# A change to a kernel

A Trainium2 kernel in raw Bass. Each change is traced through the code before it is run; then its result is given, and at the end why.

## The inputs

From the reference program:

~~~python
kernel_name = 'mk_early_fusion_d1_tok_img4096_r4_01d379'
~~~

The reference program's inputs, by name, type and shape:

~~~text
x: float32 [4, 128, 64, 2]
txt: float32 [4, 512, 1024]
L0_tok_log_dt: float32 [128]
L0_tok_B: float32 [128, 64, 2]
L0_tok_inv_A_real: float32 [128, 64]
L0_tok_A_imag: float32 [128, 64]
L0_attn_W_in: float32 [4096, 1024]
L0_attn_conv_w: float32 [2048, 4]
L0_attn_conv_b: float32 [2048]
L0_attn_Wx: float32 [96, 2048]
L0_attn_dt_ln_w: float32 [64]
L0_attn_b_ln_w: float32 [16]
L0_attn_c_ln_w: float32 [16]
L0_attn_Wdt: float32 [2048, 64]
L0_attn_dt_bias: float32 [2048]
L0_attn_A: float32 [2048, 16]
L0_attn_D_param: float32 [2048]
L0_attn_W_out: float32 [1024, 2048]
L0_ffn_A_w: float32 [512, 1024]
L0_ffn_B_w: float32 [1024, 512]
L0_ffn_Wq_w: float32 [16, 1024]
L0_ffn_keys: float32 [64, 16]
~~~

## The kernel

This version passes the check below. Parts that the changes do not touch are left out, as marked.

~~~python
import numpy as np
from contextlib import ExitStack
import concourse.bass as bass
from concourse import mybir
P = 128
F32 = mybir.dt.float32
ALU = mybir.AluOpType
ACT = mybir.ActivationFunctionType
AX = mybir.AxisListType.X
B = 4
HS, NS = 128, 64
L = 1024
KC = L // P
TOK = 640
TT = TOK // P
HALF = TOK // 2
D = 2048
DC = D // P
N = 16
R = 64
RBC = R + 2 * N
TAPS = 4
E = 64
RANK = 8
RD = 16
# ... lines 26 to 28 left out
NV = NA + NB1 + NB2
# ... lines 30 to 34 left out
LN_EPS = 1e-5
RMS_EPS = 1e-6
def tokens_part(nc, a, sem):
    with ExitStack() as ctx:
        sb = lambda name, shape: ctx.enter_context(nc.sbuf_tensor(name, shape, F32))
# ... lines 40 to 55 left out
        ps = [ctx.enter_context(nc.psum_tensor(f"t_ps{g}", [P, 8, 64], F32)) for g in range(8)]
        ld, dv, ac, mm, ev, st = (sem(f"t_{x}") for x in ("ld", "dv", "ac", "mm", "ev", "st"))
# ... lines 58 to 66 left out
        def _(sp):
# ... lines 68 to 84 left out
            for c in range(B):
                sp.dma_start(a["h_all"][c, P:TOK, :], a["txt"][c]).then_inc(st, 16)
# ... lines 87 to 91 left out
        def _(act):
            act.wait_ge(ld, 16 * 14)
            act.activation(small["dt"][:], ldt[:], ACT.Exp).then_inc(ac, 1)
            act.activation(small["are"][:], iar[:], ACT.Exp).then_inc(ac, 1)
            act.wait_ge(dv, marks_mag)
            act.activation(mag[:], mag[:], ACT.Exp).then_inc(ac, 1)
# ... lines 98 to 101 left out
        def _(dve):
# ... lines 103 to 128 left out
            lo, hi = slice(0, 64), slice(64, P)
            v2 = slice(NA + NB1, NV)
# ... lines 131 to 154 left out
            def complex_product(ore, oim, xr, xi, yr, yi):
                tt("p0", xr, yr, ALU.mult)
                tt("p1", xi, yi, ALU.mult)
                tt(ore, s["p0"][:], s["p1"][:], ALU.subtract)
                tt("p0", xr, yi, ALU.mult)
                tt("p1", xi, yr, ALU.mult)
                tt(oim, s["p0"][:], s["p1"][:], ALU.add)
            complex_product("mr", "mi", s["nr"][:], ni, s["inr"][:], s["ini"][:])
            complex_product("gr", "gi", br[:], bi[:], s["mr"][:], s["mi"][:])
            link(dve.tensor_scalar(s["gr"][:], s["gr"][:], 2.0, None, ALU.mult))
            link(dve.tensor_scalar(s["gb"][:], s["gi"][:], nsgn, 2.0, ALU.mult, ALU.mult))
            link(dve.tensor_scalar(s["gbn"][:], s["gb"][:], -1.0, None, ALU.mult))
            va = slice(0, NA)
            for dst, first, second, g2 in ((q_own, own, swp, "gb"), (q_swp, swp, own, "gbn")):
                link(dve.tensor_tensor(dst[:], first[:, :, va], over_v(s["gr"][:], NA), ALU.mult))
                link(dve.tensor_tensor(q_tmp[:], second[:, :, va], over_v(s[g2][:], NA), ALU.mult))
                link(dve.tensor_tensor(dst[:], dst[:], q_tmp[:], ALU.add))
            link(dve.tensor_scalar(ca[:].rearrange("p h c -> p c h"), cr[:], sgn, None, ALU.mult))
            link(dve.tensor_scalar(cb[:].rearrange("p h c -> p c h"), ci[:], -1.0, None, ALU.mult))
            shape = [P, HS, B, NA]
            wv = w[:].rearrange("p h (c x) -> p h c x", c=B)
            tmpw = tmp.rearrange("p h (c x) -> p h c x", c=B)
            link(dve.tensor_tensor(wv, q_own[:].unsqueeze(2).broadcast_to(shape),
                                   ca[:].unsqueeze(3).broadcast_to(shape), ALU.mult))
            link(dve.tensor_tensor(tmpw, q_swp[:].unsqueeze(2).broadcast_to(shape),
                                   cb[:].unsqueeze(3).broadcast_to(shape), ALU.mult))
            link(dve.tensor_tensor(w[:], w[:], tmp, ALU.add))
            marks["w"] = count[0]
            for g in range(8):
                dve.wait_ge(mm, g + 1)
                dve.tensor_copy(kout[:, 8 * g:8 * g + 8, :], ps[g][:]).then_inc(ev, 1)
        @block.tensor
        def _(pe):
            pe.wait_ge(dv, marks["w"])
            for g in range(8):
                for x in range(8):
                    for hh in range(2):
                        h = 64 * hh + 8 * g + x
                        last = pe.matmul(ps[g][64 * hh:64 * hh + 64, x, :], w[:, h, :], e2[:, h, :],
                                         start=True, stop=True)
# ... lines 195 to 201 stand in the diff
    return DMA * count + DMA
def over_chunks(eng, body):
    with eng.Fori(0, DC // 2 - 1) as c2:
        for place in range(2):
            body(2 * c2 + place, place, c2, False)
    for place in range(2):
        body(DC - 2 + place, place, DC // 2 - 1, place == 1)
def row(t, i):
    return t[bass.ds(i, 1)].squeeze(0)
def mixer_part(nc, a, sem):
    with ExitStack() as ctx:
        sb = lambda name, shape: ctx.enter_context(nc.sbuf_tensor(name, shape, F32))
        pair = lambda name: [sem(f"{name}{x}") for x in range(2)]
        b_bc, c_bc = sb("b_bc", [P, N, TOK]), sb("c_bc", [P, N, TOK])
# ... lines 216 to 222 stand in the diff
        u_y = sb("u_y", [P, 2, TOK])
        delta = sb("delta", [P, 2, TOK])
        du = sb("du", [P, 2, TOK])
        s_gate = sb("s_gate", [P, TOK])
        sp_tmp = sb("sp_tmp", [P, TOK])
        ssmT = sb("ssmT", [RBC, TOK])
        w_u = sb("w_u_sb", [P, 2, KC, P])
        w_g = sb("w_g_sb", [P, 2, KC, P])
        w_dt = sb("w_dt_sb", [R, 2, P])
        w_x = sb("w_x_sb", [P, DC * RBC])
        a_par = sb("a_par", [P, DC * N])
        conv_w = sb("conv_w_sb", [P, DC * TAPS])
        vec = sb("vec", [P, 3 * DC])
# ... lines 236 to 263 stand in the diff
                for s in counters:
                    pool.sem_inc(s, CREDIT)
                for s in (u_st, y_st):
                    pool.sem_inc(s, DMA)
        block = ctx.enter_context(nc.Block())
# ... lines 269 to 275 stand in the diff
                             (conv_b, a["conv_b"]), (dt_bias, a["dt_bias"]), (d_par, a["D"]),
                             (ident[:], a["ident"])):
                sp.dma_start(dst, src).then_inc(cst_ld, DMA)
# ... lines 279 to 295 stand in the diff
            def store_u(j):
                sp.wait_ge(u_act, done(j + 1))
                sp.dma_start(row(a["u_scr"], j), u_new[:]).then_inc(u_st, DMA)
            def store_y(b, c, place, i):
                sp.wait_ge(y_ok, done(i + 1))
                dst = a["y_scr"][TT * b:TT * b + TT, :, bass.ds(c, 1), :].squeeze(2).rearrange("t p k -> p t k")
                sp.dma_start(dst, u_y[:, place].rearrange("p (t k) -> p t k", t=TT)).then_inc(y_st, DMA)
            def broadcast_bc(b):
                sp.wait_ge(ssm_cp, done(2 * (b + 1)))
                sp.dma_start(a["bc_scr"][b], ssmT[R:RBC, :]).then_inc(bc_st, DMA)
                sp.wait_ge(bc_st, DMA * (b + 1))
                for g in range(4):
# ... lines 308 to 332 stand in the diff
                        load_slot(c + 1, 1 - place, i + 1)
                        if ahead:
# ... lines 335 to 362 stand in the diff
                act.activation(u_new[:], u_new[:], ACT.Silu).then_inc(u_act, 1)
            def softplus(step, c, place, i):
                bias = dt_bias[:, bass.ds(c, 1)]
                if step == 0:
                    act.wait_ge(dl_mm, done(i + 1))
                    act.wait_ge(du_ok, done(i - 1))
                    act.wait_ge(dl_add, done(i))
                    act.activation(v2(delta[:, place]), hv(g0), ACT.Relu, bias=bias).then_inc(dl_act, 1)
                    act.activation(v2(sp_tmp[:]), hv(g0), ACT.Abs, bias=bias).then_inc(dl_act, 1)
                elif step == 1:
                    act.wait_ge(dl_act, done(4 * i + 2))
                    act.activation(sp_tmp[:], sp_tmp[:], ACT.Exp, scale=-1.0).then_inc(dl_act, 1)
# ... lines 375 to 407 stand in the diff
                            act.wait_ge(dl_add, done(i + 1))
# ... lines 409 to 421 stand in the diff
            for b in range(B):
                def slot(c, place, c2, last, b=b):
                    i = c + DC * b
                    for n in range(N):
                        k = N * i + n
                        if n == 0:
# ... lines 428 to 450 stand in the diff
                    dve.wait_ge(u_tap, done(j + 1))
                else:
                    dve.wait_ge(u_conv, done(3 * j + s))
                lo = TAPS - 2 - s
                dve.scalar_tensor_tensor(out=u_new[:], in0=raw[:, lo:lo + TOK],
                                         scalar=conv_w[:, bass.ds(c * TAPS + TAPS - 2 - s, 1)], in1=u_new[:],
                                         op0=ALU.mult, op1=ALU.add).then_inc(u_conv, 1)
            def step_size(place, i, uses):
                dve.wait_ge(dl_act, done(4 * i + 4))
                dve.tensor_tensor(delta[:, place], delta[:, place], sp_tmp[:], ALU.add).then_inc(dl_add, 1)
# ... lines 461 to 487 stand in the diff
            dve.memset(consts[:, 2:3], 1.0).then_inc(setup, 1)
            dve.memset(inv_count[:, 0], 1.0 / R).then_inc(setup, 1)
            dve.memset(inv_count[:, 1:3], 1.0 / N).then_inc(setup, 1)
            dve.memset(zero[:], 0.0).then_inc(setup, 1)
            dve.memset(raw[:, 0:TAPS - 1], 0.0).then_inc(setup, 1)
            dve.wait_ge(cst_ld, DMA * 10)
            dve.wait_ge(setup, done(7))
            layer_norm(0)
            with dve.Fori(0, DC // 2) as c2:
# ... lines 497 to 536 stand in the diff
        def _(pe):
# ... lines 538 to 556 stand in the diff
                pe.wait_ge(u_act, done(j + 1))
                for t in range(TT):
# ... lines 559 to 565 stand in the diff
                    last = pe.transpose(g0[0:RBC, t // 4, P * (t % 4):P * (t % 4) + P], ssm[:, t, :], ident[:])
                last.then_inc(ssm_tr, 1)
            def step_product(place, i, uses):
                pe.wait_ge(wdt_ld[place], DMA * uses)
                for x in range(2):
                    last = pe.matmul(g0[:, x, 0:HALF], w_dt[:, place, :], ssmT[0:R, half(x)], start=True, stop=True)
                last.then_inc(dl_mm, 1)
            pe.wait_ge(cst_ld, DMA * 10)
            pe.wait_ge(setup, done(7))
# ... lines 575 to 624 stand in the diff
                        for x in range(2):
# ... lines 626 to 633 stand in the diff
    with ExitStack() as ctx:
        sb = lambda name, shape: ctx.enter_context(nc.sbuf_tensor(name, shape, F32))
        pair = lambda name: [sem(f"{name}{x}") for x in range(2)]
        w_out, w_a, w_b = sb("w_out_sb", [P, DC, L]), sb("w_a_sb", [P, KC, BN]), sb("w_b_sb", [P, MC, L])
        w_q, keys = sb("w_q_sb", [P, KC, RD]), sb("keys_sb", [RD, E])
        ident = sb("o_ident", [P, P])
        y_t = sb("y_t", [P, 2, DC, P])
        h = sb("o_h", [P, 2, L])
        xn = sb("o_xn", [P, L])
        xnT = sb("o_xnT", [P, KC, P])
        zg, zgT = sb("zg", [P, BN]), sb("zgT", [P, MC, P])
        qT = sb("qT", [RD, P])
        score, left, ex = sb("score", [P, E]), sb("left", [P, 2, E]), sb("ex", [P, E])
        top = sb("top", [P, 2, 8])
        carrier = sb("carrier", [P, 5])
        scal = sb("scal", [P, 4])
        stats, mv, eps = sb("o_stats", [P, 2, 6]), sb("o_mv", [P, 4]), sb("o_eps", [P, 1])
        psum = lambda name, shape: ctx.enter_context(nc.psum_tensor(name, shape, F32))
        o_ps, t_ps, f_ps = psum("o_ps", [P, L]), psum("t_ps", [P, L]), psum("f_ps", [P, L])
        z_ps, s_ps = psum("z_ps", [P, BN]), psum("s_ps", [P, 512])
        ld, y_ld, h_ld, out_st = sem("o_ld"), pair("y_ld"), pair("h_ld"), pair("out_st")
        names = ("o_setup o_mm h2_half h2_ok o_bn o_stat o_sqrt o_rstd xn_ok xt_mm xt_cp q_mm q_cp z_mm s_mm "
                 "carried sel sel_r sel_exp zg_ok zt_mm zt_cp f_mm out_ok").split()
        counters = [sem(n) for n in names]
        (o_setup, o_mm, h2_half, h2_ok, o_bn, o_stat, o_sqrt, o_rstd, xn_ok, xt_mm, xt_cp, q_mm, q_cp, z_mm, s_mm,
         carried, sel, sel_r, sel_exp, zg_ok, zt_mm, zt_cp, f_mm, out_ok) = counters
        with nc.Block() as credits:
            @credits.gpsimd
            def _(pool):
                for s in counters:
                    pool.sem_inc(s, CREDIT)
                for s in out_st:
                    pool.sem_inc(s, DMA)
        block = ctx.enter_context(nc.Block())
        SEL = 9
        def over_tiles(eng, body):
            with eng.Fori(0, TILES // 2 - 1) as q2:
# ... lines 671 to 675 left out
        def _(sp):
            for dst, src in ((w_out[:], a["w_out"]), (w_a[:], a["w_a"]), (w_b[:], a["w_b"]),
                             (w_q[:], a["w_q"]), (keys[:], a["keysT"]), (ident[:], a["ident"])):
                sp.dma_start(dst, src).then_inc(ld, DMA)
            def load(q, place):
                sp.wait_ge(o_mm, done(q - 1))
                sp.dma_start(y_t[:, place], row(a["y_scr"], q)).then_inc(y_ld[place], DMA)
            def load_h(q, place, uses):
                sp.wait_ge(out_st[place], stored(uses))
                sp.dma_start(h[:, place], row(a["h_rows"], q)).then_inc(h_ld[place], DMA)
            load(0, 0)
            load_h(0, 0, 0)
            def tile(q, place, q2, last):
# ... lines 689 to 692 left out
                sp.dma_start(row(a["out"], q), h[:, place]).then_inc(out_st[place], DMA)
            over_tiles(sp, tile)
            for s in out_st:
                sp.wait_ge(s, stored(TILES // 2))
        @block.tensor
        def _(pe):
            def project(q, place, uses):
                pe.wait_ge(y_ld[place], DMA * uses)
                pe.wait_ge(h2_ok, done(q))
                for c in range(DC):
                    for x in range(2):
                        last = pe.matmul(o_ps[:, 512 * x:512 * x + 512], y_t[:, place, c, :], w_out[:, c, 512 * x:512 * x + 512],
                                         start=(c == 0), stop=(c == DC - 1))
                last.then_inc(o_mm, 1)
            pe.wait_ge(ld, DMA * 6)
            project(0, 0, 1)
            def tile(q, place, q2, last):
                pe.wait_ge(xn_ok, done(q + 1))
                pe.wait_ge(zt_cp, done(q))
                for m in range(KC):
                    mm = pe.transpose(t_ps[:, P * m:P * m + P], xn[:, P * m:P * m + P], ident[:])
                mm.then_inc(xt_mm, 1)
                pe.wait_ge(xt_cp, done(q + 1))
                for m in range(KC):
                    mm = pe.matmul(s_ps[0:RD, 0:P], w_q[:, m, :], xnT[:, m, :], start=(m == 0), stop=(m == KC - 1))
                mm.then_inc(q_mm, 1)
                pe.wait_ge(zg_ok, done(q))
                for m in range(KC):
                    mm = pe.matmul(z_ps[:], xnT[:, m, :], w_a[:, m, :], start=(m == 0), stop=(m == KC - 1))
                mm.then_inc(z_mm, 1)
# ... lines 723 to 727 left out
                for m in range(MC):
                    mm = pe.transpose(t_ps[:, P * m:P * m + P], zg[:, P * m:P * m + P], ident[:])
                mm.then_inc(zt_mm, 1)
                pe.wait_ge(zt_cp, done(q + 1))
                pe.wait_ge(out_ok, done(q))
                for m in range(MC):
                    for x in range(2):
                        mm = pe.matmul(f_ps[:, 512 * x:512 * x + 512], zgT[:, m, :], w_b[:, m, 512 * x:512 * x + 512],
                                       start=(m == 0), stop=(m == MC - 1))
                mm.then_inc(f_mm, 1)
            over_tiles(pe, tile)
        @block.scalar
        def _(act):
            def deviation(q):
                act.wait_ge(o_stat, done(q + 1))
                act.activation(mv[:, 2:3], mv[:, 1:2], ACT.Sqrt, bias=eps[:]).then_inc(o_sqrt, 1)
            act.wait_ge(o_setup, done(1))
            deviation(0)
            def tile(q, place, q2, last):
                act.wait_ge(xt_mm, done(q + 1))
                act.wait_ge(z_mm, done(q))
                act.copy(xnT[:].rearrange("p k t -> p (k t)"), t_ps[:]).then_inc(xt_cp, 1)
                act.wait_ge(q_mm, done(q + 1))
                act.copy(qT[:], s_ps[0:RD, 0:P]).then_inc(q_cp, 1)
                act.wait_ge(sel, done(SEL * q + 3))
                act.activation(ex[:], score[:], ACT.Exp, bias=scal[:, 0:1]).then_inc(sel_exp, 1)
# ... lines 754 to 757 left out
                act.copy(zgT[:].rearrange("p m t -> p (m t)"), t_ps[:, 0:BN]).then_inc(zt_cp, 1)
            over_tiles(act, tile)
        @block.vector
        def _(dve):
            def front(q, place, uses):
                dve.wait_ge(o_mm, done(q + 1))
                dve.wait_ge(h_ld[place], DMA * uses)
                dve.tensor_tensor(h[:, place], h[:, place], o_ps[:], ALU.add).then_inc(h2_ok, 1)
                dve.wait_ge(h2_ok, done(q + 1))
                for x in range(2):
                    dve.bn_stats(stats[:, x], h[:, place, 512 * x:512 * x + 512]).then_inc(o_bn, 1)
                dve.wait_ge(o_bn, done(2 * q + 2))
                dve.tensor_copy(carrier[:, 0:1], stats[:, 0, 0:1]).then_inc(carried, 1)
                dve.bn_aggr(mv[:, 0:2], stats[:].rearrange("p x s -> p (x s)")).then_inc(o_stat, 1)
                dve.wait_ge(o_sqrt, done(q + 1))
                dve.reciprocal(mv[:, 3:4], mv[:, 2:3]).then_inc(o_rstd, 1)
                dve.wait_ge(o_rstd, done(q + 1))
                dve.wait_ge(xt_mm, done(q))
                dve.tensor_scalar(xn[:], h[:, place], mv[:, 0:1], mv[:, 3:4], ALU.subtract, ALU.mult).then_inc(xn_ok, 1)
            dve.memset(eps[:], LN_EPS).then_inc(o_setup, 1)
            front(0, 0, 1)
            def tile(q, place, q2, last):
                at = q * SEL
                def link(step, ins):
                    ins.then_inc(sel, 1)
                    dve.wait_ge(sel, done(at + step))
# ... lines 784 to 797 left out
                dve.tensor_reduce(scal[:, 1:2], ex[:], AX, ALU.add).then_inc(sel, 1)
                dve.wait_ge(sel, done(at + 9))
                dve.reciprocal(scal[:, 2:3], scal[:, 1:2]).then_inc(sel_r, 1)
# ... lines 801 to 805 left out
                dve.tensor_tensor(zg[:].rearrange("p (e r) -> p e r", e=E), z_ps[:].rearrange("p (e r) -> p e r", e=E),
                                  ex[:].unsqueeze(2).broadcast_to([P, E, RANK]), ALU.mult).then_inc(zg_ok, 1)
# ... lines 808 to 810 left out
                dve.tensor_tensor(h[:, place], h[:, place], f_ps[:], ALU.add).then_inc(out_ok, 1)
            over_tiles(dve, tile)
def build(nc, a):
    with ExitStack() as ctx:
        sem = lambda name: ctx.enter_context(nc.semaphore(name))
        tokens_part(nc, a, sem)
        mixer_part(nc, a, sem)
        output_part(nc, a, sem)
# ... lines 819 to 868 left out
~~~

## The check

Each version is built for the chip and then run in the instruction-level simulator with its race detector on. The run must end, and the outputs must be finite and agree with the reference within bounds. A version can fail by a data race, a semaphore race, a deadlock, NaN or inf, wrong values, a read of memory that it has not written, or a refusal by the build. The simulator fills memory that was never written with NaN and refuses most reads of bytes that still belong to an earlier tile. The race detector takes semaphore waits and drains, with what follows from them, as order. Queue order serves between TensorE's matmuls and transposes, except in the row-tile case below; on another engine it does not order a compute instruction's write after an earlier compute instruction's read, whatever the distance. It also counts as data races, when nothing orders them, two engines on one PSUM bank and 32-partition quadrant, reads included; two matmuls from different row tiles of one tiling mode into one bank and quadrant; and two Pool instructions in which different Q7 cores both read or both write the same 16 partitions, the cores being counted from each operand's start partition. A wait on an engine's compute instruction covers its earlier compute instructions. Most reads of SBUF or PSUM bytes last written under another tensor's name are refused, padding included.

## Change 1, to the kernel above

~~~diff
--- before.py
+++ after.py
@@ -195,7 +195,8 @@
                 last.then_inc(mm, 1)
 CREDIT = 4
 DMA = 16
-RING_A, RING_U, RING_H, RING_C = 4, 2, 2, 2
+RING_A, RING_U, RING_C = 4, 2, 2
+SHARE = 4
 def done(count):
     return count + CREDIT
 def stored(count):
@@ -216,7 +217,6 @@
         xnT = sb("xnT", [P, 2, KC, TOK])
         decay = sb("decay", [P, RING_A, TOK])
         drive = sb("drive", [P, RING_U, TOK])
-        state = sb("state", [P, RING_H, TOK])
         prod = sb("prod", [P, RING_C, TOK])
         u_new = sb("u_new", [P, TOK])
         raw = sb("raw", [P, TAPS - 1 + TOK])
@@ -236,28 +236,32 @@
         conv_b, dt_bias, d_par = (vec[:, DC * x:DC * x + DC] for x in range(3))
         ln_w = sb("ln_w", [P, RBC])
         ident = sb("ident_sb", [P, P])
-        h_t = sb("h_t", [P, L])
-        stats = sb("stats", [P, 2, 6])
+        h_t = sb("h_t", [P, 2, L])
+        stats = sb("stats", [P, 2, 2, 6])
         mv = sb("mv", [P, 4])
         ssm = sb("ssm", [P, TT, RBC])
         ssm_ms = sb("ssm_ms", [P, 3, TT])
+        ssm_r = sb("ssm_r", [P, 3, TT])
+        ssm_t = sb("ssm_t", [P, 3, TT])
         inv_count = sb("inv_count", [P, 3, TT])
         consts = sb("consts", [P, 3])
         zero = sb("zero", [1, TT * RBC])
         bank_pair = lambda name: ctx.enter_context(nc.psum_tensor(name, [P, 2, 512], F32))
-        y_ps, g0, g1 = bank_pair("y_ps"), bank_pair("g0"), bank_pair("g1")
+        y_ps, g0, state_ps = bank_pair("y_ps"), bank_pair("g0"), bank_pair("state_ps")
+        state = state_ps[:].rearrange("p x t -> p (x t)")[:, 0:TOK]
+        g1 = ctx.enter_context(nc.psum_tensor("g1", [P, 512], F32))
         ssm_ps = ctx.enter_context(nc.psum_tensor("ssm_ps", [P, 512], F32))
-        cst_ld, ht_ld, bc_st = sem("cst_ld"), sem("ht_ld"), sem("bc_st")
+        cst_ld, ht_ld, bc_st = sem("cst_ld"), pair("ht_ld"), sem("bc_st")
         wu_ld, wg_ld, wdt_ld, uy_ld = pair("wu_ld"), pair("wg_ld"), pair("wdt_ld"), pair("uy_ld")
         bc_ld = [sem(f"bc_ld{g}") for g in range(4)]
         u_st, y_st = sem("u_st"), sem("y_st")
-        names = ("setup ln_bn ln_stat ln_sqrt ln_rstd ln_xn ln_tr ln_cp u_mm u_raw u_tap u_conv u_act wx_mm "
-                 "rms_dve rms_sqrt ssm_tr ssm_cp dl_mm dl_act dl_add du_ok g_mm g_act "
-                 "exp_ok drive_ok scan_ok prod_ok sum_ok y_half y_ok").split()
+        names = ("setup ln_bn ln_stat ln_root ln_newton ln_xn ln_tr ln_cp u_mm u_raw u_tap u_conv u_act wx_mm "
+                 "rms_dve rms_root ssm_tr ssm_cp dl_mm dl_act dl_add du_ok g_mm g_act "
+                 "exp_ok drive_ok drive_own scan_ok prod_ok sum_ok y_half y_ok").split()
         counters = [sem(n) for n in names]
-        (setup, ln_bn, ln_stat, ln_sqrt, ln_rstd, ln_xn, ln_tr, ln_cp, u_mm, u_raw, u_tap, u_conv, u_act, wx_mm,
-         rms_dve, rms_sqrt, ssm_tr, ssm_cp, dl_mm, dl_act, dl_add, du_ok, g_mm, g_act,
-         exp_ok, drive_ok, scan_ok, prod_ok, sum_ok, y_half, y_ok) = counters
+        (setup, ln_bn, ln_stat, ln_root, ln_newton, ln_xn, ln_tr, ln_cp, u_mm, u_raw, u_tap, u_conv, u_act, wx_mm,
+         rms_dve, rms_root, ssm_tr, ssm_cp, dl_mm, dl_act, dl_add, du_ok, g_mm, g_act,
+         exp_ok, drive_ok, drive_own, scan_ok, prod_ok, sum_ok, y_half, y_ok) = counters
         with nc.Block() as credits:
             @credits.gpsimd
             def _(pool):
@@ -269,7 +273,12 @@
         v2 = lambda t: t.rearrange("p (x t) -> p x t", x=2)
         hv = lambda t: t[:, :, 0:HALF]
         half = lambda x: slice(HALF * x, HALF * x + HALF)
-        RMS_STEPS = 11
+        RMS_STEPS = 14
+        first_banks = (g0, y_ps)
+        def pool_drives(i, n):
+            return (N - N // SHARE) * i + n + 1 - (n + 1) // SHARE
+        def own_drives(i, n):
+            return N // SHARE * i + (n + 1) // SHARE
         @block.sync
         def _(sp):
             for dst, src in ((w_x[:], a["w_x"]), (a_par[:], a["A"]), (conv_w[:], a["conv_w"]),
@@ -279,17 +288,13 @@
             for x, name in enumerate(("dt_ln", "b_ln", "c_ln")):
                 lo, hi = (0, R, R + N, RBC)[x:x + 2]
                 sp.dma_start(ln_w[:, lo:hi], a[name].partition_broadcast(P)).then_inc(cst_ld, DMA)
-            def load_h(b):
-                for t in range(TT):
-                    sp.wait_ge(ln_tr, done(TT * b + t))
-                    sp.dma_start(h_t[:], a["h_all"][b, P * t:P * t + P, :]).then_inc(ht_ld, DMA)
             def load_wu(c, place, j):
                 sp.wait_ge(u_mm, done(j - 1))
                 sp.dma_start(w_u[:, place], row(a["w_u"], c)).then_inc(wu_ld[place], DMA)
             def load_slot(c, place, i):
                 sp.wait_ge(dl_mm, done(i - 1))
                 sp.dma_start(w_dt[:, place], row(a["w_dt"], c)).then_inc(wdt_ld[place], DMA)
-                sp.wait_ge(g_mm, done(i - 1))
+                sp.wait_ge(g_mm, done(2 * i - 2))
                 sp.dma_start(w_g[:, place], row(a["w_g"], c)).then_inc(wg_ld[place], DMA)
                 sp.wait_ge(y_st, stored(i - 1))
                 sp.dma_start(u_y[:, place], row(a["u_scr"], i)).then_inc(uy_ld[place], DMA)
@@ -308,25 +313,26 @@
                     lo, hi = 4 * g, 4 * g + 4
                     k = N * (DC * b - 1) + hi
                     if b:
-                        sp.wait_ge(drive_ok, done(k))
+                        sp.wait_ge(drive_ok, done(pool_drives(DC * b - 1, hi - 1)))
                         sp.wait_ge(prod_ok, done(k))
                     sp.dma_start(b_bc[:, lo:hi, :], a["bc_scr"][b, lo:hi, :].partition_broadcast(P)).then_inc(bc_ld[g], DMA)
                     sp.dma_start(c_bc[:, lo:hi, :],
                                  a["bc_scr"][b, N + lo:N + hi, :].partition_broadcast(P)).then_inc(bc_ld[g], DMA)
-            load_h(0)
-            with sp.Fori(0, DC // 2) as c2:
+            load_wu(0, 0, 0)
+            load_wu(1, 1, 1)
+            with sp.Fori(0, DC // 2 - 1) as c2:
                 for place in range(2):
                     c = 2 * c2 + place
-                    load_wu(c, place, c)
+                    load_wu(c + 2, place, c + 2)
                     store_u(c)
+            for c in range(DC - 2, DC):
+                store_u(c)
+            sp.wait_ge(u_st, stored(DC))
+            load_slot(0, 0, 0)
+            load_wu(0, 0, DC)
+            broadcast_bc(0)
             for b in range(B):
-                broadcast_bc(b)
-                sp.wait_ge(u_st, stored(DC * (b + 1)))
-                load_slot(0, 0, DC * b)
                 ahead = b + 1 < B
-                if ahead:
-                    load_h(b + 1)
-                    load_wu(0, 0, DC * (b + 1))
                 def slot(c, place, c2, last, b=b, ahead=ahead):
                     i = c + DC * b
                     if not last:
@@ -335,28 +341,45 @@
                             load_wu(c + 1, 1 - place, i + DC + 1)
                     if ahead:
                         store_u(i + DC)
+                    if ahead and last:
+                        sp.wait_ge(u_st, stored(DC * (b + 2)))
+                        load_slot(0, 0, DC * (b + 1))
+                        if b + 2 < B:
+                            load_wu(0, 0, DC * (b + 2))
+                        broadcast_bc(b + 1)
                     store_y(b, c, place, i)
                 over_chunks(sp, slot)
             sp.wait_ge(y_st, stored(DC * B))
         @block.scalar
         def _(act):
+            def load_h(b, t):
+                act.wait_ge(ln_tr, done(TT * b + t - 1))
+                act.dma_start(h_t[:, (TT * b + t) % 2], a["h_all"][b, P * t:P * t + P, :]).then_inc(ht_ld[(TT * b + t) % 2], DMA)
+            def root(k):
+                act.wait_ge(ln_stat, done(k + 1))
+                act.activation(mv[:, 3:4], mv[:, 1:2], ACT.Ln, bias=consts[:, 0:1]).then_inc(ln_root, 1)
+                act.wait_ge(ln_root, done(2 * k + 1))
+                act.activation(mv[:, 2:3], mv[:, 3:4], ACT.Exp, scale=-0.5).then_inc(ln_root, 1)
             def layer_norm(b):
+                load_h(b, 0)
+                load_h(b, 1)
+                root(TT * b)
                 for t in range(TT):
                     k = TT * b + t
-                    act.wait_ge(ln_stat, done(k + 1))
-                    act.activation(mv[:, 2:3], mv[:, 1:2], ACT.Sqrt, bias=consts[:, 0:1]).then_inc(ln_sqrt, 1)
+                    if t + 1 < TT:
+                        root(k + 1)
                     act.wait_ge(ln_tr, done(k + 1))
-                    if t == 0 and b > 1:
-                        act.wait_ge(g_mm, done(DC * (b - 1)))
                     act.copy(xnT[:, b % 2, :, P * t:P * t + P],
-                             g0[:].rearrange("p x (k t) -> p (x k) t", t=P)).then_inc(ln_cp, 1)
-            def u_out(c, j):
+                             first_banks[k % 2][:].rearrange("p x (k t) -> p (x k) t", t=P)).then_inc(ln_cp, 1)
+                    if t + 2 < TT:
+                        load_h(b, t + 2)
+            def u_out(c, j, bank):
                 act.wait_ge(u_mm, done(j + 1))
                 act.wait_ge(u_conv, done(3 * j))
-                act.copy(v2(raw[:, TAPS - 1:]), hv(g0)).then_inc(u_raw, 1)
+                act.copy(v2(raw[:, TAPS - 1:]), hv(bank)).then_inc(u_raw, 1)
                 act.wait_ge(wx_mm, done(j))
                 act.wait_ge(u_st, stored(j))
-                act.activation(v2(u_new[:]), hv(g0), ACT.Identity, bias=conv_b[:, bass.ds(c, 1)],
+                act.activation(v2(u_new[:]), hv(bank), ACT.Identity, bias=conv_b[:, bass.ds(c, 1)],
                                scale=conv_w[:, bass.ds(c * TAPS + TAPS - 1, 1)]).then_inc(u_tap, 1)
             def u_silu(j):
                 act.wait_ge(u_conv, done(3 * j + 3))
@@ -375,33 +398,38 @@
                 else:
                     act.wait_ge(dl_act, done(4 * i + 3))
                     act.activation(sp_tmp[:], sp_tmp[:], ACT.Ln, bias=consts[:, 2:3]).then_inc(dl_act, 1)
-            def gate(i):
-                act.wait_ge(g_mm, done(i + 1))
+            def gate(x, i):
+                act.wait_ge(g_mm, done(2 * i + x + 1))
                 act.wait_ge(y_ok, done(i))
-                act.activation(v2(s_gate[:]), hv(g1), ACT.Silu).then_inc(g_act, 1)
-            def ssm_finish(b):
+                act.activation(s_gate[:, half(x)], g1[:, 0:HALF], ACT.Silu).then_inc(g_act, 1)
+            def ssm_root(b):
                 act.wait_ge(rms_dve, done(RMS_STEPS * b + 6))
-                act.activation(ssm_ms[:], ssm_ms[:], ACT.Sqrt, bias=consts[:, 1:2]).then_inc(rms_sqrt, 1)
+                act.activation(ssm_t[:], ssm_ms[:], ACT.Ln, bias=consts[:, 1:2]).then_inc(rms_root, 1)
+                act.wait_ge(rms_root, done(2 * b + 1))
+                act.activation(ssm_r[:], ssm_t[:], ACT.Exp, scale=-0.5).then_inc(rms_root, 1)
+            def ssm_out(b):
                 act.wait_ge(ssm_tr, done(b + 1))
                 act.copy(ssmT[:, 0:4 * P], g0[0:RBC, 0, :]).then_inc(ssm_cp, 1)
                 act.copy(ssmT[:, 4 * P:], g0[0:RBC, 1, 0:P]).then_inc(ssm_cp, 1)
-            act.wait_ge(setup, done(3))
+            act.wait_ge(setup, done(7))
             act.wait_ge(cst_ld, DMA * 10)
             layer_norm(0)
             with act.Fori(0, DC // 2) as c2:
                 for place in range(2):
                     c = 2 * c2 + place
-                    u_out(c, c)
+                    u_out(c, c, first_banks[place])
                     u_silu(c)
+            ssm_root(0)
+            ssm_out(0)
             for b in range(B):
                 ahead = b + 1 < B
-                ssm_finish(b)
                 for step in range(3):
                     softplus(step, 0, 0, DC * b)
                 if ahead:
                     layer_norm(b + 1)
                 def slot(c, place, c2, last, b=b, ahead=ahead):
                     i = c + DC * b
+                    finish = ahead and last
                     for n in range(N):
                         k = N * i + n
                         if n == 0:
@@ -409,13 +437,20 @@
                         act.wait_ge(scan_ok, done(k - RING_A + 1))
                         act.activation(decay[:, n % RING_A], delta[:, place], ACT.Exp,
                                        scale=a_par[:, bass.ds(c * N + n, 1)]).then_inc(exp_ok, 1)
-                        if n == 9 and ahead:
-                            u_out(c, i + DC)
+                        if n == (8 if finish else 11) and ahead:
+                            u_out(c, i + DC, g0)
+                        if n == 12 and finish:
+                            u_silu(i + DC)
+                        if n == 15 and finish:
+                            ssm_root(b + 1)
                         if n >= 13 and not last:
                             softplus(n - 13, c + 1, 1 - place, i + 1)
-                    if ahead:
+                    gate(0, i)
+                    if ahead and not finish:
                         u_silu(i + DC)
-                    gate(i)
+                    gate(1, i)
+                    if finish:
+                        ssm_out(b + 1)
                 over_chunks(act, slot)
         @block.gpsimd
         def _(pool):
@@ -428,23 +463,43 @@
                             pool.wait_ge(du_ok, done(i + 1))
                         if n % 4 == 0:
                             pool.wait_ge(bc_ld[n // 4], 2 * DMA * (b + 1))
+                        if n % SHARE == SHARE - 1:
+                            continue
                         pool.wait_ge(scan_ok, done(k - RING_U + 1))
                         pool.tensor_tensor(drive[:, n % RING_U], du[:, place], b_bc[:, n], ALU.mult).then_inc(drive_ok, 1)
                 over_chunks(pool, slot)
         @block.vector
         def _(dve):
+            def newton(v, r, t, eps, counter, at):
+                dve.scalar_tensor_tensor(out=t, in0=v, scalar=eps, in1=r, op0=ALU.add, op1=ALU.mult).then_inc(counter, 1)
+                dve.wait_ge(counter, done(at + 1))
+                dve.tensor_tensor(t, t, r, ALU.mult).then_inc(counter, 1)
+                dve.wait_ge(counter, done(at + 2))
+                dve.tensor_scalar(t, t, -0.5, 1.5, ALU.mult, ALU.add).then_inc(counter, 1)
+                dve.wait_ge(counter, done(at + 3))
+                dve.tensor_tensor(r, r, t, ALU.mult).then_inc(counter, 1)
+                dve.wait_ge(counter, done(at + 4))
+            def moments(k):
+                dve.wait_ge(ht_ld[k % 2], DMA * (k // 2 + 1))
+                for x in range(2):
+                    dve.bn_stats(stats[:, k % 2, x], h_t[:, k % 2, 512 * x:512 * x + 512]).then_inc(ln_bn, 1)
+            def gather(k):
+                dve.wait_ge(ln_bn, done(2 * k + 2))
+                dve.wait_ge(ln_xn, done(k))
+                dve.bn_aggr(mv[:, 0:2], stats[:, k % 2].rearrange("p x s -> p (x s)")).then_inc(ln_stat, 1)
             def layer_norm(b):
-                for t in range(TT):
-                    k = TT * b + t
-                    dve.wait_ge(ht_ld, DMA * (k + 1))
-                    for x in range(2):
-                        dve.bn_stats(stats[:, x], h_t[:, 512 * x:512 * x + 512]).then_inc(ln_bn, 1)
-                    dve.wait_ge(ln_bn, done(2 * k + 2))
-                    dve.bn_aggr(mv[:, 0:2], stats[:].rearrange("p x s -> p (x s)")).then_inc(ln_stat, 1)
-                    dve.wait_ge(ln_sqrt, done(k + 1))
-                    dve.reciprocal(mv[:, 3:4], mv[:, 2:3]).then_inc(ln_rstd, 1)
-                    dve.wait_ge(ln_rstd, done(k + 1))
-                    dve.tensor_scalar(h_t[:], h_t[:], mv[:, 0:1], mv[:, 3:4], ALU.subtract, ALU.mult).then_inc(ln_xn, 1)
+                moments(TT * b)
+                gather(TT * b)
+                for k in range(TT * b, TT * b + TT):
+                    more = k + 1 < TT * b + TT
+                    if more:
+                        moments(k + 1)
+                    dve.wait_ge(ln_root, done(2 * k + 2))
+                    newton(mv[:, 1:2], mv[:, 2:3], mv[:, 3:4], LN_EPS, ln_newton, 4 * k)
+                    dve.tensor_scalar(h_t[:, k % 2], h_t[:, k % 2], mv[:, 0:1], mv[:, 2:3],
+                                      ALU.subtract, ALU.mult).then_inc(ln_xn, 1)
+                    if more:
+                        gather(k + 1)
             def conv(s, c, j):
                 if s == 0:
                     dve.wait_ge(u_raw, done(j + 1))
@@ -461,27 +516,28 @@
                 dve.wait_ge(dl_add, done(i + 1))
                 dve.wait_ge(uy_ld[place], DMA * uses)
                 dve.tensor_tensor(du[:, place], delta[:, place], u_y[:, place], ALU.mult).then_inc(du_ok, 1)
-            def ssm_finish(b):
+            parts = ((0, R), (R, R + N), (R + N, RBC))
+            def ssm_squares(b):
                 at = RMS_STEPS * b
                 dve.wait_ge(wx_mm, done(DC * (b + 1)))
                 dve.tensor_copy(ssm[:].rearrange("p t r -> p (t r)"), ssm_ps[:, 0:TT * RBC]).then_inc(rms_dve, 1)
                 dve.wait_ge(rms_dve, done(at + 1))
                 dve.wait_ge(ln_tr, done(TT * (b + 1)))
-                sq = h_t[:, 0:TT * RBC].rearrange("p (t r) -> p t r", r=RBC)
+                sq = h_t[:, 0, 0:TT * RBC].rearrange("p (t r) -> p t r", r=RBC)
                 dve.tensor_tensor(sq, ssm[:], ssm[:], ALU.mult).then_inc(rms_dve, 1)
                 dve.wait_ge(rms_dve, done(at + 2))
-                parts = ((0, R), (R, R + N), (R + N, RBC))
                 for x, (lo, hi) in enumerate(parts):
                     dve.tensor_reduce(ssm_ms[:, x], sq[:, :, lo:hi], AX, ALU.add).then_inc(rms_dve, 1)
                 dve.wait_ge(rms_dve, done(at + 5))
                 dve.tensor_tensor(ssm_ms[:], ssm_ms[:], inv_count[:], ALU.mult).then_inc(rms_dve, 1)
-                dve.wait_ge(rms_sqrt, done(b + 1))
-                dve.reciprocal(ssm_ms[:], ssm_ms[:]).then_inc(rms_dve, 1)
-                dve.wait_ge(rms_dve, done(at + 7))
+            def ssm_scale(b):
+                at = RMS_STEPS * b
+                dve.wait_ge(rms_root, done(2 * b + 2))
+                newton(ssm_ms[:], ssm_r[:], ssm_t[:], RMS_EPS, rms_dve, at + 6)
                 for x, (lo, hi) in enumerate(parts):
                     dve.tensor_tensor(ssm[:, :, lo:hi], ssm[:, :, lo:hi],
-                                      ssm_ms[:, x].unsqueeze(2).broadcast_to([P, TT, hi - lo]), ALU.mult).then_inc(rms_dve, 1)
-                dve.wait_ge(rms_dve, done(at + 10))
+                                      ssm_r[:, x].unsqueeze(2).broadcast_to([P, TT, hi - lo]), ALU.mult).then_inc(rms_dve, 1)
+                dve.wait_ge(rms_dve, done(at + 13))
                 dve.tensor_tensor(ssm[:], ssm[:], ln_w[:].unsqueeze(1).broadcast_to([P, TT, RBC]), ALU.mult).then_inc(rms_dve, 1)
             dve.memset(consts[:, 0:1], LN_EPS).then_inc(setup, 1)
             dve.memset(consts[:, 1:2], RMS_EPS).then_inc(setup, 1)
@@ -497,40 +553,46 @@
                 for place in range(2):
                     for s in range(TAPS - 1):
                         conv(s, 2 * c2 + place, 2 * c2 + place)
+            ssm_squares(0)
+            ssm_scale(0)
             for b in range(B):
                 ahead = b + 1 < B
-                ssm_finish(b)
                 step_size(0, DC * b, DC // 2 * b + 1)
                 if ahead:
                     layer_norm(b + 1)
                 def slot(c, place, c2, last, b=b, ahead=ahead):
                     i = c + DC * b
-                    def product(n):
+                    finish = ahead and last
+                    for n in range(N):
                         k = N * i + n
+                        s0 = n - (6 if finish else 9)
+                        if 0 <= s0 < 3 and ahead:
+                            conv(s0, c, i + DC)
+                        if n == 12 and finish:
+                            ssm_squares(b + 1)
+                        if n == 14 and finish:
+                            ssm_scale(b + 1)
+                        if n == 14 and not last:
+                            step_size(1 - place, i + 1, c2 + (DC // 2 * b + 1 + place))
+                        if n % 4 == 0:
+                            dve.wait_ge(bc_ld[n // 4], 2 * DMA * (b + 1))
+                        if n % SHARE == SHARE - 1:
+                            dve.tensor_tensor(drive[:, n % RING_U], du[:, place], b_bc[:, n], ALU.mult).then_inc(drive_own, 1)
+                            dve.wait_ge(drive_own, done(own_drives(i, n)))
+                        else:
+                            dve.wait_ge(drive_ok, done(pool_drives(i, n)))
+                        dve.wait_ge(exp_ok, done(k + 1))
+                        dve.wait_ge(prod_ok, done(k))
+                        dve.tensor_tensor_scan(state, decay[:, n % RING_A], drive[:, n % RING_U], 0.0,
+                                               ALU.mult, ALU.add).then_inc(scan_ok, 1)
                         dve.wait_ge(scan_ok, done(k + 1))
                         dve.wait_ge(sum_ok, done(k - RING_C + 1))
-                        dve.tensor_tensor(prod[:, n % RING_C], state[:, n % RING_H], c_bc[:, n], ALU.mult).then_inc(prod_ok, 1)
-                    for n in range(N):
-                        k = N * i + n
-                        if n in (8, 9, 10) and ahead:
-                            conv(n - 8, c, i + DC)
-                        if n % 4 == 0:
-                            dve.wait_ge(bc_ld[n // 4], 2 * DMA * (b + 1))
-                        dve.wait_ge(exp_ok, done(k + 1))
-                        dve.wait_ge(drive_ok, done(k + 1))
-                        dve.wait_ge(prod_ok, done(k - RING_H + 1))
-                        dve.tensor_tensor_scan(state[:, n % RING_H], decay[:, n % RING_A], drive[:, n % RING_U], 0.0,
-                                               ALU.mult, ALU.add).then_inc(scan_ok, 1)
-                        if n:
-                            product(n - 1)
-                    product(N - 1)
-                    if not last:
-                        step_size(1 - place, i + 1, (DC // 2 * b + 1 + c2) if place == 0 else (DC // 2 * b + 2 + c2))
+                        dve.tensor_tensor(prod[:, n % RING_C], state, c_bc[:, n], ALU.mult).then_inc(prod_ok, 1)
                     dve.wait_ge(sum_ok, done(N * i + N))
                     dve.scalar_tensor_tensor(out=v2(u_y[:, place]), in0=v2(u_y[:, place]), scalar=d_par[:, bass.ds(c, 1)],
                                              in1=hv(y_ps), op0=ALU.mult, op1=ALU.add).then_inc(y_half, 1)
                     dve.wait_ge(y_half, done(i + 1))
-                    dve.wait_ge(g_act, done(i + 1))
+                    dve.wait_ge(g_act, done(2 * i + 2))
                     dve.tensor_tensor(u_y[:, place], u_y[:, place], s_gate[:], ALU.mult).then_inc(y_ok, 1)
                 over_chunks(dve, slot)
         @block.tensor
@@ -538,19 +600,33 @@
             def layer_norm(b):
                 for t in range(TT):
                     k = TT * b + t
+                    bank = first_banks[k % 2]
                     pe.wait_ge(ln_xn, done(k + 1))
-                    pe.wait_ge(ln_cp, done(k))
+                    pe.wait_ge(ln_cp, done(k - 1))
                     if t == 0 and b:
                         pe.wait_ge(dl_act, done(4 * DC * (b - 1) + 4))
+                        pe.wait_ge(y_half, done(DC * (b - 1)))
                     for m in range(KC):
-                        last = pe.transpose(g0[:, m // 4, P * (m % 4):P * (m % 4) + P], h_t[:, P * m:P * m + P], ident[:])
+                        last = pe.transpose(bank[:, m // 4, P * (m % 4):P * (m % 4) + P], h_t[:, k % 2, P * m:P * m + P], ident[:])
                     last.then_inc(ln_tr, 1)
-            def u_step(m, c, place, j, xn):
+            def u_step(m, place, bank, xn):
                 for x in range(2):
-                    last = pe.matmul(g0[:, x, 0:HALF], w_u[:, place, m, :], xnT[:, xn, m, half(x)],
+                    last = pe.matmul(bank[:, x, 0:HALF], w_u[:, place, m, :], xnT[:, xn, m, half(x)],
                                      start=(m == 0), stop=(m == KC - 1))
                 if m == KC - 1:
                     last.then_inc(u_mm, 1)
+            def u_first(place, c, uses):
+                pe.wait_ge(wu_ld[place], DMA * uses)
+                pe.wait_ge(u_tap, done(c - 1))
+                for m in range(KC):
+                    u_step(m, place, first_banks[place], 0)
+            def gate_step(s, place, xn):
+                x = s // (KC // 2)
+                for m in (2 * s % KC, 2 * s % KC + 1):
+                    last = pe.matmul(g1[:, 0:HALF], w_g[:, place, m, :], xnT[:, xn, m, half(x)],
+                                     start=(m == 0), stop=(m == KC - 1))
+                if m == KC - 1:
+                    last.then_inc(g_mm, 1)
             def clear_ssm():
                 pe.matmul(ssm_ps[:, 0:TT * RBC], zero[0:1, 0:P], zero[:], start=True, stop=False, skip_group_check=True)
             def wx(c, j):
@@ -559,7 +635,7 @@
                     last = pe.matmul(ssm_ps[:, RBC * t:RBC * t + RBC], u_new[:, P * t:P * t + P], w_x[:, bass.ds(c * RBC, RBC)],
                                      start=False, stop=False, skip_group_check=True)
                 last.then_inc(wx_mm, 1)
-            def ssm_finish(b):
+            def ssm_transpose(b):
                 pe.wait_ge(rms_dve, done(RMS_STEPS * (b + 1)))
                 pe.wait_ge(u_tap, done(DC * (b + 1)))
                 for t in range(TT):
@@ -575,50 +651,53 @@
             layer_norm(0)
             clear_ssm()
             pe.wait_ge(ln_cp, done(TT))
-            with pe.Fori(0, DC // 2) as c2:
+            u_first(0, 0, 1)
+            with pe.Fori(0, DC // 2 - 1) as c2:
                 for place in range(2):
-                    c = 2 * c2 + place
-                    pe.wait_ge(wu_ld[place], DMA * (c2 + 1))
-                    pe.wait_ge(u_tap, done(c))
-                    for m in range(KC):
-                        u_step(m, c, place, c, 0)
-                    wx(c, c)
+                    u_first(1 - place, 2 * c2 + place + 1, c2 + 1 + place)
+                    wx(2 * c2 + place, 2 * c2 + place)
+            u_first(1, DC - 1, DC // 2)
+            wx(DC - 2, DC - 2)
+            wx(DC - 1, DC - 1)
+            ssm_transpose(0)
             for b in range(B):
                 ahead = b + 1 < B
-                ssm_finish(b)
                 pe.wait_ge(ssm_cp, done(2 * (b + 1)))
                 step_product(0, DC * b, DC // 2 * b + 1)
                 if ahead:
                     layer_norm(b + 1)
+                    pe.wait_ge(rms_dve, done(RMS_STEPS * b + 1))
                     clear_ssm()
                     pe.wait_ge(ln_cp, done(TT * (b + 2)))
                 def slot(c, place, c2, last, b=b, ahead=ahead):
                     i = c + DC * b
                     j = i + DC
+                    finish = ahead and last
                     for n in range(N):
                         k = N * i + n
                         if n == 0 and ahead:
-                            pe.wait_ge(wu_ld[place], DMA * (DC // 2 * (b + 1) + c2 + 1))
+                            pe.wait_ge(wu_ld[place], DMA * (c2 + (DC // 2 * (b + 1) + 1)))
                             pe.wait_ge(dl_act, done(4 * i + 4))
-                        if n < 4 and ahead:
-                            u_step(2 * n, c, place, j, (b + 1) % 2)
-                            u_step(2 * n + 1, c, place, j, (b + 1) % 2)
-                        if n == 4:
-                            pe.wait_ge(wg_ld[place], DMA * (DC // 2 * b + c2 + 1))
-                            pe.wait_ge(g_act, done(i))
-                        if 4 <= n < 4 + KC:
-                            m = n - 4
-                            for x in range(2):
-                                mm = pe.matmul(g1[:, x, 0:HALF], w_g[:, place, m, :], xnT[:, b % 2, m, half(x)],
-                                               start=(m == 0), stop=(m == KC - 1))
-                            if m == KC - 1:
-                                mm.then_inc(g_mm, 1)
+                        if ahead:
+                            for m in ((2 * n, 2 * n + 1) if finish else (0, 1) if n == 0 else (n + 1,)):
+                                if m < KC:
+                                    u_step(m, place, g0, (b + 1) % 2)
+                        g = n - (4 if finish else 7)
+                        if g == 0:
+                            pe.wait_ge(wg_ld[place], DMA * (c2 + (DC // 2 * b + 1)))
+                            pe.wait_ge(g_act, done(2 * i))
+                        if g == KC // 2:
+                            pe.wait_ge(g_act, done(2 * i + 1))
+                        if 0 <= g < KC:
+                            gate_step(g, place, b % 2)
                         if n == 9 and not last:
                             if ahead:
                                 pe.wait_ge(u_tap, done(j + 1))
                             else:
                                 pe.wait_ge(dl_act, done(4 * i + 4))
-                            step_product(1 - place, i + 1, (DC // 2 * b + 1 + c2) if place == 0 else (DC // 2 * b + 2 + c2))
+                            step_product(1 - place, i + 1, c2 + (DC // 2 * b + 1 + place))
+                        if ahead and n == (11 if finish else 15):
+                            wx(c, j)
                         if n == 0:
                             pe.wait_ge(y_half, done(i))
                         pe.wait_ge(prod_ok, done(k + 1))
@@ -626,8 +705,8 @@
                             mm = pe.matmul(y_ps[:, x, 0:HALF], ident[:], prod[:, n % RING_C, half(x)],
                                            start=(n == 0), stop=(n == N - 1))
                         mm.then_inc(sum_ok, 1)
-                    if ahead:
-                        wx(c, j)
+                    if finish:
+                        ssm_transpose(b + 1)
                 over_chunks(pe, slot)
 def output_part(nc, a, sem):
     TILES = B * TT
~~~

### Trace

1. Hunks in order.
- Constants: RING_H dropped, SHARE = 4 added.
- SBUF: `state` removed; `h_t` and `stats` get two slots; `ssm_r`, `ssm_t` added.
- PSUM: `state_ps` (two banks) holds the scan output; `g1` shrinks to one bank.
- Semaphores: `ht_ld` becomes a pair; `ln_root`, `ln_newton`, `rms_root`, `drive_own` replace or join the counters.
- Helpers: RMS_STEPS = 14, `first_banks`, `pool_drives`, `own_drives`.
- sync: h loads leave; `load_slot` waits `g_mm` at 2i-2; `broadcast_bc` moves into the last slot.
- scalar: h loads by DMA, Ln/Exp roots, gate split in two halves, a `finish` branch.
- gpsimd: skips n = 3, 7, 11, 15.
- vector: Newton refinement, own drives, product right after each scan, `finish` branch.
- tensor: alternating first banks, `gate_step` with one g1 bank, `finish` positions.

2. PSUM total: `y_ps` 2, `g0` 2, `state_ps` 2, `g1` 1, `ssm_ps` 1 = 8 banks, exactly the eight the Trainium skill's page "PSUM — Partial Sum Buffer" gives. The scan writes fp32 to PSUM from SBUF inputs; the product reads `state` (PSUM) with `c_bc` (SBUF), one PSUM input, which that page allows. SBUF: 5120 bytes freed; 4096 + 48 + 120 added. No space trouble.

3. First layer norm. Load k goes to slot k % 2 after `ln_tr` done(k-1), so transposes through k-2 have ended. k = 0 and 1 load freely; k = 2 waits for transpose 0. PE writes bank `first_banks[k % 2]` after `ln_cp` done(k-1), so copy k-2 is over. Does `gather(k+1)` overwrite mv while `tensor_scalar` k reads it? `dve.wait_ge(ln_xn, done(k))` inside gather(k+1) becomes done(k+1), which covers it. ACT's Ln into mv column 3 waits on that gather's `ln_stat`, after Newton k used column 3 as t. Closed.

4. First projection: `u_first(place, c)` waits `u_tap` done(c-1), so the bank's user c-2 has been read; chunk 0 in g0 follows `ln_cp` done(5). Chunk 1 in y_ps is free, copies of k = 1 and 3 being done. Closed.

5. Drives. `pool_drives(0, 2)` = 3, `pool_drives(0, 4)` = 4, `pool_drives(0, 15)` = 12; `own_drives(0, 3)` = 1. The own write at n = 3 hits slot 1, last read by scan 1, and DVE has waited `scan_ok` for scan 2. Pool's n = 5 write waits for scan 3. Does DVE read `du` unordered after its own `du_ok` write? Pool waits `du_ok` before drive 0 and DVE waits `drive_ok` for it, so order follows. Closed.

6. Single-buffered state: scan k waits `prod_ok` done(k), so every earlier product has read it; product k waits `scan_ok` done(k+1). No race.

7. Waits in an ordinary slot, which now runs product and scan in lockstep. PE at n = 11 (g = 4) waits `g_act` done(2i+1), i.e. `gate(0, i)`. ACT issues `gate(0, i)` after its loop over n, whose n = 15 exp waits `scan_ok` done(k-3), k = 16i+15, i.e. scans 0 to 11. With PE stopped at n = 11, sums 0 to 10 are done; product n needs sums through n-2, so products through 12 run and scan 13 runs. ACT therefore passes n = 15.
 The other blocks: DVE conv at n = 9 needs ACT's `u_out` at n = 11, whose exp needs scans 0 to 7, already done. `step_size` at n = 14 needs softplus step 2 at ACT n = 15, needing scans 0 to 11 and `dl_mm` from PE n = 9. PE at n = 9 waits `u_tap` from the same `u_out`. PE's `wx` at n = 15 needs `u_silu`, issued after gate(0). All move; ordinary slots do not hang.

8. The finish slot, b = 0, c = 15, i = 15 (`place == 1` in the tail of `over_chunks` sets last). Here `g = n - (4 if finish else 7)`, so with KC = 8, g = 4 falls at n = 8:
 `if g == KC // 2: pe.wait_ge(g_act, done(2 * i + 1))`
 that is 31 gates beyond the credit. Earlier slots gave 30. The 31st is `gate(0, 15)`. Could another instruction supply it? `g_act` is incremented in `gate` only, and `gate(0, i)` stands at the level of the `for n` loop, after it, in finish slots too. The credit of 4 is inside `done`, so it gives no slack.

9. What ACT must pass first. Its n = 15 exp waits `scan_ok` done(16·15 + 12): scans 0 to 11 of this slot. With PE held at n = 8, before that trip's sum, sums 0 to 7 are done. DVE: product 9 needs sum 7 and runs; scan 10 runs; product 10 waits `sum_ok` done(k-1), i.e. sum 8, never issued. Scan 11 stands behind it. So ACT's exp at n = 14 (scans 0 to 10) passes and n = 15 does not. PE waits for ACT, ACT for DVE, DVE for PE.

10. Is there a second closing edge? ACT at n = 15 also runs `ssm_root(b + 1)`, which waits `rms_dve` done(14·1 + 6), produced by `ssm_squares(1)` at DVE n = 12. That waits `wx_mm` done(32), whose last increment is PE's `wx(c, j)` at n = 11, behind the n = 8 wait. So even a deeper ring would leave the cycle: gate(0) after ssm_root, ssm_root after wx, wx after gate(0). No schedule avoids either, since each engine issues its own stream in order.

11. Remaining places, briefly. `layer_norm(1)` on PE waits `dl_act` 4 and `ln_cp`, and starts in y_ps for k = 5 with `y_half` done(0); its copies end before the first sum by `ln_cp` done(10). `ssm_squares` uses `h_t[:, 0]`; ACT's reload of that slot follows `rms_root`, which waited `rms_dve` 6, after the reductions. `clear_ssm` waits `rms_dve` done(1), after the copy out of `ssm_ps`. `broadcast_bc(b + 1)` waits both drive counts and `prod_ok`, the latter covering DVE's own drive reads. No earlier race or unwritten read is found.

12. Weighing: the accesses traced are ordered, and ordinary slots move. In the last slot of b = 0 the tensor queue waits for the first gate half at n = 8 while the scalar queue can issue it only after n = 15, which needs scan 11 and `wx` from the held tensor queue. This is certain on every schedule, so the run is expected to stop there with all engines waiting.

Verdict before the run: it deadlocks (chance of passing: 3 in 100).

### Result

The version deadlocked.

~~~text
DeadlockException: Deadlock detected!
simulate(): machine quiescent with 49 timeline(s) still parked — deadlock:
  core 0 I-1775: parked on SemWait { wait: SyncWait { sync_type: semaphore, id: 151, ant_name: Some("scan_ok"), wait_mode: sem_ge_imm, wait_value: Some(256), wait_reg: None }, receive_overhead_ns: 8 }
  core 0 I-3760: parked on SemWait { wait: SyncWait { sync_type: semaphore, id: 151, ant_name: Some("scan_ok"), wait_mode: sem_ge_imm, wait_value: Some(256), wait_reg: None }, receive_overhead_ns: 35 }
  core 0 I-5346: parked on SemWait { wait: SyncWait { sync_type: semaphore, id: 153, ant_name: Some("sum_ok"), wait_mode: sem_ge_imm, wait_value: Some(253), wait_reg: None }, receive_overhead_ns: 7 }
[cut]
~~~

## Trying a fix

Steps 8 to 10 found it. I-1775 and I-3760 want `scan_ok` 256 = done(252), scan 11; I-5346 wants `sum_ok` 253 = done(249), before product 10; the list is cut. A repair that only moves `gate(0, i)` must issue it after `u_out`, before trip 15.

~~~diff
--- before.py
+++ after.py
@@ -440,4 +440,6 @@
                         if n == (8 if finish else 11) and ahead:
                             u_out(c, i + DC, g0)
+                        if n == 10 and finish:
+                            gate(0, i)
                         if n == 12 and finish:
                             u_silu(i + DC)
@@ -446,5 +448,6 @@
                         if n >= 13 and not last:
                             softplus(n - 13, c + 1, 1 - place, i + 1)
-                    gate(0, i)
+                    if not finish:
+                        gate(0, i)
                     if ahead and not finish:
                         u_silu(i + DC)
~~~

At n = 10 the scalar queue needs scans 0 to 6 and the gate matmul of the tensor queue's n = 7, both reachable after `u_out` at n = 8. The tensor queue then passes n = 8, `wx` follows `u_silu`, and `ssm_root` can finish. Each half is still issued once, so `g_act` counts hold; `y_ok` protects `s_gate`. The remaining risk is a race in batches 1 to 3 or at their boundaries, which the stop hid. Chance of passing: 86 in 100.

The patched version passed the check.

The run confirms that the finish slots of b = 0 to 2 now end and that no race, NaN or wrong value follows in the simulator; the patched version was not run on a chip. The patch cures the circular wait and adds no semaphore. It gives up a little freedom: in a finish slot the scalar queue's exps from n = 11 on stand behind the first gate half. The ordinary slots and b = 3 need no mending.

## Why change 1 failed

The deciding rule, from the code: each engine issues its own stream in order, so an instruction that another queue awaits must not stand behind a wait that can end only through what that queue issues after its own wait. Before the change `g1` had two banks, and the tensor queue waited only for the previous slot's `g_act`, never for a gate of its own slot. These waits are real semaphores, so a chip would hang too (not run).

The trace in hindsight. The verdict was right, and steps 8 and 9 decided it. Step 11 is false in "waits both drive counts and `prod_ok`": `broadcast_bc` waits one drive count, `drive_ok`, plus `prod_ok`, which covers the vector queue's own drives; `drive_own` is not waited there. The result bears out step 7, since the ordinary slots of b = 0 got through. The second cycle of step 10, through `ssm_root` and `wx`, holds in the code but is not shown by the message; the patched version lacks it too, since the gate now precedes n = 15.

To carry over. When a buffer is shrunk so that a queue must wait mid-slot for its reader, check that no wait ahead of the reader on its queue depends on what the held queue issues after its own wait, and do so for each special last-slot schedule. Waits that the held queue's earlier instructions satisfy are harmless, as in the ordinary slots.
